# A change to a kernel

A Trainium2 kernel in raw Bass. Each change is traced through the code before it is run; then its result is given, and at the end why.

## The kernel

This version passes the check below. Parts that the changes do not touch are left out, as marked.

~~~python
import concourse.bass as bass
from concourse import mybir
from contextlib import ExitStack
def build_gnn(nc, x, src, dst, etype, wc, wn, bias0, self_w, self_b, rel_w, rel_b, ln1_w, ln1_b, w1, b1, w2, b2,
              ln2_w, ln2_b, out):
    fp32, fp16, i32 = mybir.dt.float32, mybir.dt.float16, mybir.dt.int32
    ALU, ACT, AX = mybir.AluOpType, mybir.ActivationFunctionType, mybir.AxisListType
    N, D = x.shape
    E = src.shape[0]
    R = rel_w.shape[0]
    F = w1.shape[1]
    P = 128
    EPS = 1e-5
    BR = 125
    NB = N // BR
    KD, KF = D // P, F // P
    EP = 125
    EC = E // EP
# ... lines 19 to 23 left out
    PAIR = 2 * P
    NP = (E + NB * (PAIR - 1)) // PAIR
    T = 2 * NP
    DONE = [NP * (j + 1) // NB for j in range(NB)]
    assert T % 8 == 0 and T % 4 == 0
    RING = 10
    BATCH = 8
    WIDE = 96
    assert NP <= WIDE and 4 * WIDE <= 512
    SORTS = -(-EC // BATCH)
    ONEHOTS = T // BATCH
    REP = 8
# ... lines 36 to 43 left out
    EARLY = 2
    ALPHA_IN = [b - EARLY for b in range(NB)]
# ... lines 46 to 49 left out
    RANK_B = [1, 2, 3, 4, 6, 7, 9, 11, 12]
    KEYS_B = [86, 88]
# ... lines 52 to 58 left out
    LISTS_C = NP + 1
# ... lines 60 to 84 left out
    W2_ORDER = [j for s in range(NP + 40) for j, f in w2_at(s) if f == KF - 1]
    W1_ORDER = [u for s in range(NP + 40) for u in w1_at(s)]
    W1_AT = {u: n for n, u in enumerate(W1_ORDER)}
    W2_AT = {j: n for n, j in enumerate(W2_ORDER)}
    assert W2_ORDER == list(range(NB))
    SPLIT_C = [2, 6, 10, 14]
    NORM_AT = {("h1", j): j for j in range(NB)}
    for s in range(NP + 40):
        for j in slots_at(s, -1):
# ... lines 94 to 103 stand in the diff
        TRU["x1", j] = len(TRU)
    MMU_A, MMU_B, MMU_S, MMU_C = NB, 2 * NB, 2 * NB + NB * R, 2 * NB + NB * (R + 1)
    AHEAD = 3
    SELF_IN = [j - AHEAD for j in range(NB)]
    beta_table = nc.dram_tensor("beta_table", [N, 2 * D], fp16, kind="Internal").ap()
    message_table = nc.dram_tensor("message_table", [N, R * 2 * D], fp16, kind="Internal").ap()
    tables = [beta_table, message_table.rearrange("n (r d) -> (n r) d", r=R)]
    ctx = ExitStack()
    with ctx:
        def sb(name, shape, dt=fp32):
            return ctx.enter_context(nc.sbuf_tensor(name, shape, dt))
        def ps(name, shape, dt=fp32):
            return ctx.enter_context(nc.psum_tensor(name, shape, dt))
        def sem(name):
            return ctx.enter_context(nc.semaphore(name))
        def words(shape, dt):
# ... lines 120 to 122 left out
            return -(-(n * (2 if dt == fp16 else 4)) // 32) * 8
        def zone(name, *uses):
            got, most = [], 0
            for use in uses:
                with ExitStack() as stack:
                    got += [stack.enter_context(nc.sbuf_tensor(n, s, d)) for n, s, d in use]
                most = max(most, sum(words(s, d) for _, s, d in use))
            sb(name, [P, most])
            return got
        CW = D + 2
# ... lines 133 to 139 stand in the diff
        ACC = [ACC0, ACC1]
        def h1T(j, part):
            return ACC0[:, j, :].bitcast(fp16)[:, part * KD * BR:(part + 1) * KD * BR]
        REL_W, wn_raw, wc_raw, WN_P, p2_rep, W1_P, W2_P = zone(
            "zone_weights", [("REL_W", [P, R, 2, KD, D], fp16)],
            [("wn_raw", [P, KD, D], fp32), ("wc_raw", [P, KD, D], fp32), ("WN_P", [P, 2, KD, D], fp16),
             ("p2_rep", [EP, EC, REP], fp16)],
            [("W1_P", [P, 2, KD, F], fp16), ("W2_P", [P, 2, KF, D], fp16)])
        SELF_W, beta_out, bias_raw, xq = zone("zone_self", [("SELF_W", [P, 2, KD, D], fp16)],
                                    [("beta_out", [P, 3, 2 * D], fp16), ("bias_raw", [R + 2, D], fp32)], [("xq", [P, 4, D], fp32)])
        raws = [sb("raw", [P, KD * D]), raw1, raw2]
        h0T, msg_out, GP, gl = zone("zone_h0T", [("h0T", [P, 2, NB, KD * BR], fp16)],
                                    [("msg_out", [P, 2, R, 2 * D], fp16)],
                                    [("GP", [P, 2, 2, KF, 2 * BR], fp16), ("gl", [P, 4, 2 * BR], fp32)])
        WC_P, h1, xT = zone("zone_h1", [("WC_P", [P, 2, KD, D], fp16)],
                                 [("h1", [P, 2, D], fp32)],
# ... lines 156 to 177 stand in the diff
        ln1_sb = sb("ln1_sb", [P, 2, KD])
        junk = sb("junk", [P, KF])
        b1_sum = sb("b1_sum", [P, 1])
        ident = sb("ident", [P, P])
        iota16 = sb("iota16", [P, PAIR], fp16)
        iota_f = sb("iota_f", [P, P])
        index_p = sb("index_p", [P, 1])
        zeros16 = sb("zeros16", [P, 4 * WIDE], fp16)
        ones16 = sb("ones16", [P, P], fp16)
        upper16 = sb("upper16", [P, P], fp16)
        twos = sb("twos", [P, P])
        sel_at = sb("sel_at", [P, 2])
        last = sb("last", [EP, NB + 1], fp16)
        counts16 = sb("counts16", [EP, NB], fp16)
        total_i = sb("total_i", [P, NB], i32)
# ... lines 193 to 199 stand in the diff
        tp = sb("tp", [P, NT])
        bsq = sb("bsq", [R + 2, 1])
        t_f = sb("t_f", [P, NT])
        t_q = sb("t_q", [P, NT], i32)
        s_e = sb("s_e", [P, 2, NT], i32)
        s_i = sb("s_i", [P, 2, NT], i32)
        S = s_i[:, 0, :].bitcast(fp32)
# ... lines 207 to 218 left out
        perm_ps = ps("perm_ps", [P, 512])
        mm = [ps(f"mm{n}", [P, 512]) for n in range(2)]
        tr = ps("tr", [P, 512])
        edges_in = sem("edges_in")
        x_in = [sem(f"x_in{c}") for c in range(2)]
        wn_in, wc_in, bias_in, small_in, ln_in = (sem(n) for n in ("wn_in", "wc_in", "bias_in", "small_in", "ln_in"))
# ... lines 225 to 231 stand in the diff
        sums_made, scales_made = sem("sums_made"), sem("scales_made")
        mean0, var0, pow0, rstd0 = (sem(n) for n in ("mean0", "var0", "pow0", "rstd0"))
        var_ready, rstd_made = sem("var_ready"), sem("rstd_made")
        sums0 = sem("sums0")
# ... lines 236 to 241 left out
        sorted_ = sem("sorted")
        lists_ready, perm_free = sem("lists_ready"), sem("perm_free")
# ... lines 244 to 267 left out
        def _(sp):
            for n, e in enumerate((src, dst, etype)):
                for lo, hi in ((0, 112), (112, EP)):
                    sp.dma_start(edges[lo:hi, n, :], e[lo * EC:hi * EC].rearrange("(p j) -> p j", j=EC)
# ... lines 272 to 307 left out
            for j in range(NB):
                sp.wait_ge(keys_made, 1)
# ... lines 310 to 318 left out
                if j == NB - 2:
                    sp.wait_ge(sorted_, 2)
                    for v, to in ((ln1_w, LN1W), (ln1_b, LN1B), (ln2_w, LN2W), (b2, B2), (ln2_b, LN2B)):
                        sp.dma_start(to[:, :], v.partition_broadcast(P)).then_inc(ln_in, 16)
# ... lines 323 to 325 left out
            for j in range(NB):
                sp.wait_ge(keys_made, 2)
                at = sp.value_load(ids[0:1, 1, j:j + 1], min_val=0, max_val=NB - 1)
                sp.wait_ge(y_ready, j + 1)
                for lo, hi in SPLITS:
                    sp.dma_start(outb[lo:hi, bass.ds(at, 1), :], ob[lo:hi, j % 2, :].unsqueeze(1)
# ... lines 332 to 335 left out
        def _(pool):
# ... lines 337 to 340 left out
                nc.gpsimd.tensor_tensor(rstd[0:BR, s:s + 1], var[0:BR, s:s + 1], minus_half[0:BR, 0:1], ALU.pow
                                        ).then_inc(rstd_made, 1)
            nc.gpsimd.iota(iota_f[:, :], [[1, P]], base=0, channel_multiplier=0, allow_small_or_imprecise_dtypes=True)
            nc.gpsimd.iota(index_p[:, :], [[0, 1]], base=0, channel_multiplier=1, allow_small_or_imprecise_dtypes=True
# ... lines 345 to 350 stand in the diff
            nc.gpsimd.memset(tp[:, :], 0.0).then_inc(consts, 1)
            for c, (a, b) in enumerate(XCUT):
                pool.wait_ge(var0, c + 1)
                nc.gpsimd.tensor_tensor(lnsum[0:BR, 3, a:b], lnsum[0:BR, 2, a:b], minus_half[0:BR, 0:b - a], ALU.pow
                                        ).then_inc(pow0, 1)
            pool.wait_ge(placed, 1)
            for b in range(NB):
                nc.gpsimd.memset(ACC0[0:BR, b, :], 0.0).then_inc(acc_clear, 1)
            for l in range(2):
                pool.wait_ge(lists_ready, l + 1)
# ... lines 361 to 366 left out
                def gather(t):
                    n = l * T + t
# ... lines 369 to 375 left out
                for i in range(NP + (TAIL, 40)[l]):
                    for t in range(2 * (i + LEAD), min(2 * (i + LEAD) + 2, T)):
# ... lines 378 to 384 left out
        def _(act):
            steps = [0]
            def done(ins):
                ins.then_inc(act_step, 1)
                steps[0] += 1
                act.wait_ge(act_step, steps[0])
            def square_sum(of, to):
                return nc.scalar.activation(of, of, ACT.Square, accum_out=to)
            def seg_scales(l, n):
# ... lines 394 to 396 left out
                for c in range(min(BY_ACT[l][n], EC - n * BATCH)):
                    col = n * BATCH + c
                    ins = nc.scalar.activation(paid[0:EP, n % 2, c, 1, :], tileh[0:EP, c, :], ACT.Copy,
                                               scale=pay2[:, l, col:col + 1])
                ins.then_inc(paid_2, 1)
            def reps(l):
                act.wait_ge(reps_wanted, l + 1)
                nc.scalar.copy(p1_rep[:, :, :], p116[:, :].unsqueeze(2).to_broadcast([EP, EC, REP])
# ... lines 405 to 446 left out
            def raw_sum(n, to):
                q = RAWS[n]
                act.wait_ge(raw_in[q], 16 * (RAW_USE[n] + 1))
                square_sum(raws[q][:, :], to).then_inc(raw_free[q], 1)
            for n in range(SORTS):
# ... lines 452 to 471 left out
                if n == SUMS_A[R]:
                    act.wait_ge(raw_free[0], R + 1)
                    act.sem_inc(sums_made, 1)
                if n == SCALE_B + 4:
                    act.wait_ge(scales_made, 2)
                    nc.scalar.activation(BIAS[0:R + 2, :], bias_raw[:, :], ACT.Copy, scale=K[0:R + 2, K_BIAS:K_BIAS + 1]
# ... lines 478 to 483 stand in the diff
                nc.scalar.activation(h1T(j, 0), tr[:, 0:KD * BR], ACT.Copy, scale=HS).then_inc(hT_high, 1)
            for i in range(NP + TAIL):
                if i in SPLIT_B:
                    q = SPLIT_B.index(i)
# ... lines 488 to 493 left out
                            act.wait_ge(beta_stored[s], 32 * len(range(s, NB, 3)))
                    act.wait_ge(raw_in[RAWS[n]], 16 * (RAW_USE[n] + 1))
                    to = REL_W[:, q, 0] if q < R else SELF_W[:, 0]
                    nc.scalar.activation(to, raws[RAWS[n]][:, :].rearrange("p (k n) -> p k n", k=KD), ACT.Copy,
# ... lines 498 to 503 stand in the diff
                    if n == 13:
                        act.wait_ge(raw_free[0], RAW_USE[n] + 1)
                        act.sem_inc(sums_made, 1)
                if i == 22:
                    act.wait_ge(raw_free[1], 1)
                    act.wait_ge(raw_free[2], 1)
                if 22 <= i < 22 + NB:
                    nc.scalar.activation(ACC1[0:BR, i - 22, :], zeros16[0:BR, 0:1].to_broadcast([BR, CW]), ACT.Copy
                                         ).then_inc(acc_clear, 1)
                for j in slots_at(i, LAG):
                    act.wait_ge(rstd_made, j + 1)
                    if j >= 2:
                        act.wait_ge(tr_ready, TRU["h1", j - 2] + 1)
# ... lines 517 to 533 left out
            def self_sum(j):
# ... lines 535 to 539 left out
                act.sem_inc(mm_free, 1)
            for j in range(AHEAD):
                self_sum(j)
            for i in range(NP + 40):
# ... lines 544 to 546 left out
                if i in SPLIT_C:
# ... lines 548 to 554 left out
                    if q < 2:
                        to, k = W1_P[:, 0, 2 * h:2 * h + 2], W1C
                        ins = nc.scalar.activation(to, raw[:, :].rearrange("p (k n) -> p k n", k=2), ACT.Copy,
                                                   scale=S[:, k:k + 1])
                    else:
                        to, k = W2_P[:, 0, 4 * h:4 * h + 4], W2C
                        ins = nc.scalar.activation(to, raw[:, :].rearrange("p (k n) -> p k n", k=4), ACT.Copy,
                                                   scale=S[:, k:k + 1])
                    ins.then_inc(w_high, 1)
                for j in slots_at(i, TRANS + 1):
                    g, a = GROUP_OF[j]
                    act.wait_ge(tr_ready, TRU["x1", j] + 1)
                    if g >= 2 and a == 0:
                        act.wait_ge(mm_ready, MMU_C + W1_AT[g - 2, KF - 1] + 1)
                    nc.scalar.activation(xT[:, g % 2, 0, :, a * BR:(a + 1) * BR],
                                         tr[:, 0:KD * BR].rearrange("p (k n) -> p k n", k=KD), ACT.Copy,
# ... lines 571 to 585 left out
        def _(dve):
            steps = [0]
            def mark(ins):
                ins.then_inc(dve_step, 1)
                steps[0] += 1
                return steps[0]
            def settle():
                dve.wait_ge(dve_step, steps[0])
            def done(ins):
                mark(ins)
                settle()
            V = nc.vector
            def rank_blocks(l):
                seg, other = edges[:, l, :], edges[:, 1 - l, :]
                mark(V.tensor_scalar(ia[:, :], seg, MAGIC, None, ALU.mult))
                V.tensor_scalar(p116[:, :], other, 1.0, None, ALU.add).then_inc(reps_wanted, 1)
                settle()
                done(V.tensor_scalar(ib[:, :], ia[:, :], SHIFT, None, ALU.logical_shift_right))
                done(V.tensor_copy(blk16[:, :], ib[:, :]))
                mark(V.scalar_tensor_tensor(out=segf[:, :], in0=blk16[:, :], scalar=float(-BR), in1=seg, op0=ALU.mult,
                                            op1=ALU.add))
            def rank_masks(l):
                settle()
                for k in range(NB):
                    mark(V.tensor_scalar(mask[l][:, k, :], blk16[:, :], float(k), None, ALU.is_equal))
                if l == 0:
                    done(V.tensor_scalar(pay2[:, l, :], segf[:, :], 1.0, None, ALU.add))
                    mark(V.tensor_copy(p2_rep[:, :, :], pay2[:, l, :].unsqueeze(2).to_broadcast([EP, EC, REP])))
                else:
                    done(V.scalar_tensor_tensor(out=pay2[:, l, :], in0=edges[:, 2, :], scalar=float(1 << TYPE_AT),
                                                in1=segf[:, :], op0=ALU.mult, op1=ALU.add))
                    mark(V.tensor_scalar(pay2[:, l, :], pay2[:, l, :], 1.0, None, ALU.add))
                settle()
            def rank_scan(l):
                done(V.tensor_tensor_scan(seen[l][:, :, :].rearrange("p k j -> p (k j)"),
                                          ones16[0:EP, 0:1].to_broadcast([EP, NB * EC]),
                                          mask[l][:, :, :].rearrange("p k j -> p (k j)"), 0.0, ALU.mult, ALU.add))
                done(V.tensor_copy(last[:, 1:NB + 1], seen[l][:, :, EC - 1]))
                V.tensor_tensor(counts16[:, :], last[:, 1:NB + 1], last[:, 0:NB], ALU.subtract).then_inc(counts_made, 1)
            def rank_order(l):
                dve.wait_ge(tr_ready, TRU[f"rank{l}"] + 1)
                below, total = tr[0:EP, 0:NB], tr[:, NB:2 * NB]
                n, v, at = npairs[:, l, :], order[:, l, :], start[:, l, :]
                done(V.tensor_scalar(total_i[:, :], total, float(PAIR - 1), None, ALU.add))
                done(V.tensor_scalar(total_i[:, :], total_i[:, :], 8, None, ALU.logical_shift_right))
                done(V.tensor_copy(n, total_i[:, :]))
                done(V.scalar_tensor_tensor(out=v, in0=n, scalar=16.0, in1=iota_f[:, 0:NB], op0=ALU.mult, op1=ALU.add))
                others = [P, NB, NB]
                done(V.tensor_tensor(less[:, :, :], v.unsqueeze(1).to_broadcast(others),
                                     v.unsqueeze(2).to_broadcast(others), ALU.is_lt))
                done(V.tensor_tensor(lessn[:, :, :], less[:, :, :], n.unsqueeze(1).to_broadcast(others), ALU.mult))
                done(V.tensor_reduce(at, lessn[:, :, :], AX.X, ALU.add))
                done(V.scalar_tensor_tensor(out=place_at[0:EP, l, :], in0=at[0:EP], scalar=float(PAIR), in1=below,
                                            op0=ALU.mult, op1=ALU.add))
                V.sem_inc(tr_free, 1)
                done(V.scalar_tensor_tensor(out=place_at[0:EP, l, :], in0=place_at[0:EP, l, :], scalar=-1.0,
                                            in1=last[:, 0:NB], op0=ALU.add, op1=ALU.subtract))
            def rank_places(l, ks):
                for k in ks:
                    mark(V.scalar_tensor_tensor(out=place[l][:, k, :], in0=seen[l][:, k, :],
                                                scalar=place_at[0:EP, l, k:k + 1], in1=mask[l][:, k, :], op0=ALU.add,
                                                op1=ALU.mult))
            def rank_sum(l):
                settle()
                p = place[l]
                done(V.tensor_tensor(p[:, 0:5, :], p[:, 0:5, :], p[:, 5:10, :], ALU.add))
                done(V.tensor_tensor(p[:, 5:7, :], p[:, 0:2, :], p[:, 2:4, :], ALU.add))
                done(V.tensor_tensor(p[:, 7, :], p[:, 5, :], p[:, 6, :], ALU.add))
                done(V.tensor_tensor(ia[:, :], p[:, 7, :], p[:, 4, :], ALU.add))
                if l == 0:
                    V.sem_inc(placed, 1)
# ... lines 657 to 672 stand in the diff
                done(V.tensor_tensor(lessn[0:1, :, :], less[0:1, :, :],
                                     iota_f[0:1, 0:NB].unsqueeze(1).to_broadcast([1, NB, NB]), ALU.mult))
                done(V.tensor_reduce(ids_f[:, l, :], lessn[0:1, :, :], AX.X, ALU.add))
                done(V.tensor_copy(ids[:, l, :], ids_f[:, l, :]))
                if l:
                    done(V.tensor_tensor(lessn[0:1, :, :], less[0:1, :, :],
                                         slot[0:1, 0, :].unsqueeze(1).to_broadcast([1, NB, NB]), ALU.mult))
                    done(V.tensor_reduce(ids_f[:, 2, :], lessn[0:1, :, :], AX.X, ALU.add))
                    done(V.tensor_copy(ids[:, 2, :], ids_f[:, 2, :]))
                V.sem_inc(keys_made, 1)
            def sort_onehots(l, n):
                cols = min(BATCH, EC - n * BATCH)
                c = slice(n * BATCH, n * BATCH + cols)
                b = n % 2
                def wide(rep, width):
                    return rep[:, c, :].unsqueeze(2).to_broadcast([EP, cols, width // REP, REP])
                def numbers(width):
                    return iota16[0:EP, 0:width].rearrange("p (a r) -> p a r", r=REP).unsqueeze(1).to_broadcast(
                        [EP, cols, width // REP, REP])
                def made(t):
                    return t.rearrange("p c (a r) -> p c a r", r=REP)
                if n >= 2:
# ... lines 695 to 700 stand in the diff
                    dve.wait_ge(paid_1, l * SORTS + n)
                    if ACT_PAID[l * SORTS + n]:
                        dve.wait_ge(paid_2, ACT_PAID[l * SORTS + n])
                V.tensor_tensor(tiles, numbers(WIDE), wide(tile_rep, WIDE), ALU.is_equal).then_inc(tile_made, 1)
                dve.wait_ge(tile_made, l * SORTS + n + 1)
                a = BY_ACT[l][n]
                if cols > a:
                    V.tensor_tensor(made(paid[0:EP, b, a:cols, 1, :]), tiles[:, a:], wide(p2_rep, WIDE)[:, a:], ALU.mult)
                V.tensor_tensor(made(paid[0:EP, b, 0:cols, 0, :]), tiles, wide(p1_rep, WIDE), ALU.mult
                                ).then_inc(paid_1, 1)
            def sorted_lists():
                by_pair = perm_ps[:, 0:4 * WIDE].rearrange("p (f h w) -> p h w f", f=2, h=2)
                return by_pair[:, 0, 0:NP, :], by_pair[:, 1, 0:NP, :]
            def pairs_of(tiles):
                return tiles.rearrange("p (w f) -> p w f", f=2)
            def lists(l):
                dve.wait_ge(sorted_, l + 1)
                p1, p2 = sorted_lists()
                if l == 0:
                    done(V.tensor_scalar(pairs_of(gidx[:, 0, :]), p1, -1.0, 0.0, ALU.add, ALU.max))
                    V.sem_inc(lists_ready, 1)
                else:
                    done(V.tensor_scalar(pairs_of(pay_i[:, 2, :]), p1, -1.0, 0.0, ALU.add, ALU.max))
                    mark(V.tensor_scalar(pay_i[:, 2, :], pay_i[:, 2, :], R, None, ALU.mult))
                    done(V.tensor_copy(pairs_of(pay_i[:, 0, :]), p2))
                    mark(V.tensor_scalar(pay_i[:, 1, :], pay_i[:, 0, :], TYPE_AT, None, ALU.logical_shift_right))
                    done(V.tensor_scalar(pay_i[:, 0, :], pay_i[:, 0, :], 2 ** TYPE_AT - 1, None, ALU.bitwise_and))
# ... lines 728 to 743 stand in the diff
            key_regs = [dve.alloc_register(f"key{u}") for u in range(4)]
            keys = [None] * 4
            def add_pair(l, i):
                if i % 4 == 0:
                    dve.load(key_regs, key_row[0:1, l, i:i + 4])
                    keys[:] = [dve.snap(r, min_val=0, max_val=NB - 1) for r in key_regs]
                n = l * NP + i
                dve.wait_ge(tile_done, 2 * (n + 1))
                dve.wait_ge(added, n)
                a = ACC[l][0:BR, bass.ds(keys[i % 4], 1), 0:D + 1]
                V.tensor_tensor(a, a, pair[n % 2][0:BR, 0:D + 1].unsqueeze(1), ALU.add).then_inc(added, 1)
# ... lines 755 to 758 left out
            def moments(of, s):
                done(V.bn_stats(stats[0:BR, s, :], of))
                done(V.bn_aggr(mv[0:BR, s, :], stats[0:BR, s, :]))
                mark(V.tensor_scalar(negmu[0:BR, s:s + 1], mv[0:BR, s, 0:1], -1.0, None, ALU.mult))
                V.tensor_scalar(var[0:BR, s:s + 1], mv[0:BR, s, 1:2], EPS, None, ALU.add).then_inc(var_ready, 1)
            def scales(a, b, name):
                dve.wait_ge(tr_ready, TRU[name] + 1)
                w = slice(a, b)
                done(V.tensor_copy(t_f[:, w], tr[:, 32:32 + b - a]))
                V.sem_inc(tr_free, 1)
# ... lines 769 to 771 left out
                done(V.tensor_scalar(t_q[:, w], t_f[:, w].bitcast(i32), 24, None, ALU.logical_shift_right))
                mark(V.tensor_scalar(s_e[:, 0, w], t_q[:, w], -1, 205, ALU.mult, ALU.add))
# ... lines 774 to 780 left out
            V.sem_inc(cleared, 1)
            dve.wait_ge(consts, 2)
            mark(V.tensor_scalar(upper16[:, :], iota_f[:, :], index_p[:, 0:1], None, ALU.is_gt))
            mark(V.tensor_scalar(ident[:, :], iota_f[:, :], index_p[:, 0:1], None, ALU.is_equal))
            done(V.tensor_scalar(sel_at[:, 0:1], index_p[:, :], 32.0, -32.0, ALU.is_ge, ALU.mult))
            done(V.tensor_tensor(sel_at[:, 1:2], sel_at[:, 0:1], index_p[:, :], ALU.add))
            done(V.tensor_scalar(SEL[:, :, :], iota16[:, 0:R + 2].unsqueeze(2).to_broadcast([P, R + 2, BR]),
                                 sel_at[:, 1:2], HS, ALU.is_equal, ALU.mult))
            V.sem_inc(cleared, 1)
# ... lines 790 to 794 left out
            scales(WN, WC, "scale_a")
            done(V.tensor_scalar(const(K_WN), RS[:, WN:WN + 1], 32.0, None, ALU.mult))
            V.sem_inc(scales_made, 1)
# ... lines 798 to 815 left out
            rank_tiles(0)
# ... lines 817 to 826 left out
            def weight_low(n, of, to, high, k):
                dve.wait_ge(w_high, n)
                return V.scalar_tensor_tensor(out=to, in0=of, scalar=S[0:to.shape[0], k:k + 1], in1=high, op0=ALU.mult,
                                              op1=ALU.subtract)
            for n in range(SORTS):
# ... lines 832 to 845 left out
                if n == SCALE_B:
                    dve.wait_ge(sums_made, 2)
                    done(V.tensor_scalar(tp[:, SELF:SELF + 1], tp[:, SELF:SELF + 1], float(KD + 1), None, ALU.add))
                    V.scalar_tensor_tensor(out=tp[0:R + 2, WC:W1C], in0=ident[0:R + 2, 0:R + 2], scalar=bsq[:, :],
                                           in1=tp[0:R + 2, WC:W1C], op0=ALU.mult, op1=ALU.add).then_inc(sums_made, 1)
                if n == SCALE_B + 3:
                    scales(WC, W1C, "scale_b")
                    mark(V.tensor_scalar(const(K_WC), RS[:, WC:WC + 1], 1.0 / HS, None, ALU.mult))
                    done(V.tensor_reduce(const(K_MIN), S[:, REL:SELF], AX.X, ALU.min))
                    mark(V.tensor_scalar(const(K_SELF), RS[:, SELF:SELF + 1], 1.0 / HS, None, ALU.mult))
                    mark(V.tensor_scalar(K[:, K_REL:K_REL + R], RS[:, REL:SELF], const(K_MIN), TO_TABLE, ALU.mult,
                                         ALU.mult))
                    done(V.reciprocal(const(K_MSG), const(K_MIN)))
                    mark(V.tensor_scalar(const(K_MSG), const(K_MSG), 32.0, None, ALU.mult))
                    done(V.tensor_tensor(sq6[:, :], S[0:R + 2, WC:W1C], ident[0:R + 2, 0:R + 2], ALU.mult))
                    done(V.tensor_reduce(K[0:R + 2, K_BIAS:K_BIAS + 1], sq6[:, :], AX.X, ALU.add))
                    V.sem_inc(scales_made, 1)
            def add_alpha(b):
                u = MMU_A + b
                dve.wait_ge(mm_ready, u + 1)
# ... lines 866 to 880 stand in the diff
            for i in range(NP + TAIL):
                if i % 4 == 0 and 4 <= i < NP - 4:
                    onehots(0, i // 4 + 1)
                for b in range(EARLY, NB):
                    if ALPHA_IN[b] + 1 == i:
                        add_alpha(b)
                if i < NP:
                    add_pair(0, i)
                for j in slots_at(i, -1):
# ... lines 890 to 897 left out
                    done(V.scalar_tensor_tensor(out=a.unsqueeze(1), in0=a.unsqueeze(1), scalar=inv[0:BR, j:j + 1],
# ... lines 899 to 902 left out
                    V.tensor_copy(XA[0:BR, at, :], a.unsqueeze(1)).then_inc(x_kept, 1)
                for q in range(R + 1):
                    if SPLIT_B[q] + 1 == i:
                        to = REL_W[:, q] if q < R else SELF_W[:, :]
                        n = 5 + q
                        weight_low(4 + q, raws[RAWS[n]][:, :].rearrange("p (k n) -> p k n", k=KD), to[:, 1],
                                   to[:, 0], REL + q).then_inc(w_low, 1)
                        dve.wait_ge(w_low, 4 + q)
                        V.sem_inc(raw_free[RAWS[n]], 1)
                if i == SELF_PLUS:
                    dve.wait_ge(raw_in[RAWS[5 + R]], 16 * (RAW_USE[5 + R] + 1))
                    for k in range(KD):
                        d = raws[RAWS[5 + R]][:, k * D + k * P:k * D + (k + 1) * P]
                        ins = V.tensor_tensor(d, d, ident[:, :], ALU.add)
                        if k == KD - 1:
                            ins.then_inc(self_plus, 1)
                        else:
                            mark(ins)
                if i == RANK_B[0]:
                    rank_blocks(1)
                if i == RANK_B[1]:
                    rank_masks(1)
                if i == RANK_B[2]:
                    rank_scan(1)
                if i == RANK_B[4]:
                    rank_order(1)
                if i == RANK_B[5]:
                    rank_places(1, range(5))
                if i == RANK_B[6]:
                    rank_places(1, range(5, NB))
                if i == RANK_B[7]:
# ... lines 934 to 945 stand in the diff
                    settle()
                    V.tensor_tensor(tp[:, W1C:W1C + 1], tp[:, W1C:W1C + 1], b1_sum[:, :], ALU.add).then_inc(sums_made, 1)
                if i == SCALE_C:
                    scales(W1C, NT, "scale_c")
                    mark(V.tensor_scalar(const(K_X), S[:, LNW:LNW + 1], 2.0 ** -5, None, ALU.mult))
                    done(V.tensor_tensor(const(K_PRE), RS[:, LNW:LNW + 1], RS[:, W1C:W1C + 1], ALU.mult))
                    mark(V.tensor_scalar(const(K_PRE), const(K_PRE), 2.0 ** 5, None, ALU.mult))
# ... lines 953 to 956 left out
                    V.sem_inc(scales_made, 1)
                for j in slots_at(i, TRANS + 1):
                    dve.wait_ge(hT_high, j + 1)
                    V.scalar_tensor_tensor(out=h1T(j, 1), in0=tr[:, 0:KD * BR], scalar=HS, in1=h1T(j, 0), op0=ALU.mult,
                                           op1=ALU.subtract).then_inc(hT_low, 1)
                    dve.wait_ge(hT_low, j + 1)
                    V.sem_inc(tr_free, 1)
                if i == LISTS_C:
                    lists(1)
                    seg_reps(1)
# ... lines 967 to 969 left out
                for j, m in units_at(i):
# ... lines 971 to 977 left out
                    V.sem_inc(mm_free, 1)
# ... lines 979 to 982 left out
            def second_norm(j):
                dve.wait_ge(w2_ready, j + 1)
                done(V.scalar_tensor_tensor(out=xq[0:BR, j % 4, :], in0=perm_ps[0:BR, :],
                                            scalar=K[0:BR, K_OUT:K_OUT + 1], in1=xq[0:BR, j % 4, :], op0=ALU.mult,
                                            op1=ALU.add))
                V.sem_inc(w2_free, 1)
                v = xq[0:BR, j % 4, :]
                moments(v, 2 + j % 2)
                mark(V.scalar_tensor_tensor(out=v, in0=v, scalar=mv[0:BR, 2 + j % 2, 0:1], in1=LN2W[0:BR, :],
                                            op0=ALU.subtract, op1=ALU.mult))
            def output(j):
# ... lines 994 to 999 left out
                done(V.scalar_tensor_tensor(out=v, in0=v, scalar=rstd[0:BR, 2 + j % 2:3 + j % 2], in1=LN2B[0:BR, :],
                                            op0=ALU.mult, op1=ALU.add))
                V.tensor_tensor(ob[0:BR, j % 2, :].unsqueeze(1), v.unsqueeze(1), XA[0:BR, at, :], ALU.add
                                ).then_inc(y_ready, 1)
            for i in range(NP + 40):
                if i % 4 == 0 and 4 <= i < NP - 4:
# ... lines 1006 to 1013 left out
                if i < NP:
                    add_pair(1, i)
                for j in slots_at(i, -1):
                    dve.wait_ge(added, NP + DONE[j])
# ... lines 1018 to 1025 left out
                    done(V.scalar_tensor_tensor(out=v.unsqueeze(1), in0=ACC1[0:BR, j, 0:D].unsqueeze(1),
# ... lines 1027 to 1029 left out
                    mark(V.scalar_tensor_tensor(out=v, in0=v, scalar=mv[0:BR, j % 2, 0:1], in1=LN1W[0:BR, :],
                                                op0=ALU.subtract, op1=ALU.mult))
                for j in slots_at(i, LAG):
# ... lines 1033 to 1035 left out
                    V.scalar_tensor_tensor(out=v, in0=v, scalar=rstd[0:BR, j % 2:j % 2 + 1], in1=LN1B[0:BR, :],
                                           op0=ALU.mult, op1=ALU.add).then_inc(x1_made, 1)
                for q in range(4):
                    if SPLIT_C[q] + 1 == i:
                        n = 14 + q
                        h = q % 2
                        k, of, col = ((2, W1_P, W1C), (4, W2_P, W2C))[q // 2]
                        weight_low(9 + q, raws[0][:, :].rearrange("p (k n) -> p k n", k=k),
                                   of[:, 1, k * h:k * h + k], of[:, 0, k * h:k * h + k], col).then_inc(w_low, 1)
                        dve.wait_ge(w_low, 9 + q)
                        V.sem_inc(raw_free[0], 1)
                for j in slots_at(i, TRANS + 1):
                    g, a = GROUP_OF[j]
                    dve.wait_ge(xT_high, j + 1)
                    V.scalar_tensor_tensor(out=xT[:, g % 2, 1, :, a * BR:(a + 1) * BR],
                                           in0=tr[:, 0:KD * BR].rearrange("p (k n) -> p k n", k=KD),
# ... lines 1052 to 1054 left out
                    V.sem_inc(tr_free, 1)
                    done(V.tensor_tensor(xq[0:BR, j % 4, :], xq[0:BR, j % 4, :], B2[0:BR, :], ALU.add))
# ... lines 1057 to 1061 left out
        def _(pe):
            def mul(*a, **k):
                return nc.tensor.matmul(*a, **k)
            def tr_bank(name):
                pe.wait_ge(tr_free, TRU[name])
                return tr
# ... lines 1068 to 1071 left out
            def rank_totals(l):
                pe.wait_ge(counts_made, l + 1)
                bank = tr_bank(f"rank{l}")
                mul(bank[0:EP, 0:NB], upper16[0:EP, 0:EP], counts16[:, :], start=True, stop=True)
                mul(bank[:, NB:2 * NB], ones16[0:EP, :], counts16[:, :], start=True, stop=True).then_inc(tr_ready, 1)
            def scale_sums(a, b, name, made):
# ... lines 1078 to 1083 stand in the diff
                pe.wait_ge(paid_1, l * SORTS + n + 1)
                if ACT_PAID[l * SORTS + n + 1]:
                    pe.wait_ge(paid_2, ACT_PAID[l * SORTS + n + 1])
                if n == 0:
                    if l:
                        pe.wait_ge(perm_free, l)
                    whole_bank(True)
                for c in range(min(BATCH, EC - n * BATCH)):
                    col = n * BATCH + c
                    for half in range(2):
                        ins = mul(perm_ps[:, half * 2 * WIDE:(half + 1) * 2 * WIDE],
                                  plain[0:EP, n % 2, c, half * P:(half + 1) * P],
                                  paid[0:EP, n % 2, c, :, :].rearrange("p h t -> p (h t)"), start=False, stop=False)
                if n == SORTS - 1:
                    ins = whole_bank(False)
                ins.then_inc(sorted_ if n == SORTS - 1 else sort_used, 1)
            def three_terms(bank, left, right, ks, first, last_):
                for k in ks:
                    high, low = left(0, k), left(1, k)
                    ins = mul(bank, high, right(0, k), start=(first and k == ks[0]), stop=False)
                    mul(bank, high, right(1, k), start=False, stop=False)
                    ins = mul(bank, low, right(0, k), start=False, stop=(last_ and k == ks[-1]))
# ... lines 1106 to 1112 left out
            scale_sums(WN, WC, "scale_a", 1)
            for n in range(SORTS):
                sort_columns(0, n)
                for b in range(NB):
                    if TR_IN[b] == n:
# ... lines 1118 to 1120 left out
                        for k in range(KD):
                            ins = nc.tensor.transpose(pair[b % 2][:, k * BR:(k + 1) * BR],
                                                      H0[0:BR, b, k * P:(k + 1) * P], ident[0:BR, 0:BR])
# ... lines 1124 to 1131 left out
                if n == SCALE_B + 1:
                    scale_sums(WC, W1C, "scale_b", 3)
            pe.wait_ge(beta_low, NB)
            pe.wait_ge(h0T_low, NB)
            pe.sem_inc(mm_free, NB)
            def gather_pair(l, i):
                n = l * NP + i
# ... lines 1139 to 1141 left out
                bank = pair[n % 2][0:BR, :]
                for half in range(2):
# ... lines 1144 to 1146 left out
                    mul(bank[:, 0:D], ones_of, rows[:, t % RING, 0:D], start=(half == 0), stop=False)
                    mul(bank[:, 0:D], ones_of, rows[:, t % RING, D:2 * D], start=False, stop=(half == 1))
                    mul(bank[:, D:D + 1], ones_of, ones16[:, 0:1], start=(half == 0), stop=(half == 1)
                        ).then_inc(tile_done, 1)
            def alpha(b):
                pe.wait_ge(w_low, 2)
                u = MMU_A + b
                bank = mm_bank(u)[0:BR, :]
                three_terms(bank, of_h0(b), lambda part, k: WC_P[:, part, k, :], range(KD), True, False)
# ... lines 1156 to 1162 stand in the diff
                    gather_pair(0, i)
                for b in range(NB):
                    if ALPHA_IN[b] == i:
                        alpha(b)
                if i == RANK_B[3]:
# ... lines 1168 to 1173 stand in the diff
                    for k in range(KD):
                        ins = nc.tensor.transpose(bank[:, k * BR:(k + 1) * BR], h1[0:BR, j % 2, k * P:(k + 1) * P],
                                                  ident[0:BR, 0:BR])
                    ins.then_inc(tr_ready, 1)
                for j, h in halves_at(i):
# ... lines 1179 to 1182 left out
                    if part == 0:
                        bank = mm_bank(u)
                        if j == 0:
                            pe.wait_ge(w_low, 4 + m)
                    bank = mm[u % 2][0:BR, :]
                    right = lambda part_, k, m=m: REL_W[:, m, part_, k, :]
                    three_terms(bank, of_h1(j), right, [0, 1] if part == 0 else [2, 3], part == 0, False)
                    if part == 1:
                        mul(bank, SEL[:, m + 1, :], BIAS[:, :], start=False, stop=True).then_inc(mm_ready, 1)
                if i - 3 in SORT_OF:
                    sort_columns(1, SORT_OF[i - 3])
            def self_unit(j):
# ... lines 1195 to 1197 left out
                bank = mm_bank(u)[0:BR, :]
                three_terms(bank, of_h1(j), lambda part, k: SELF_W[:, part, k, :], range(KD), True, False)
                mul(bank, SEL[:, R + 1, :], BIAS[:, :], start=False, stop=True).then_inc(mm_ready, 1)
            for j in range(AHEAD):
                self_unit(j)
            for i in range(NP + 40):
                if i < NP:
# ... lines 1205 to 1208 left out
                for j in slots_at(i, TRANS):
                    pe.wait_ge(x1_made, j + 1)
                    bank = tr_bank(("x1", j))
                    for k in range(KD):
                        ins = nc.tensor.transpose(bank[:, k * BR:(k + 1) * BR], xq[0:BR, j % 4, k * P:(k + 1) * P],
                                                  ident[0:BR, 0:BR])
                    ins.then_inc(tr_ready, 1)
                for g, f in w1_at(i):
# ... lines 1217 to 1222 left out
                    bank = mm_bank(u)[:, 0:nodes]
                    for k in range(KD):
                        high, low = (W1_P[:, part, k, f * P:(f + 1) * P] for part in range(2))
                        xh, xl = (xT[:, g % 2, part, k, 0:nodes] for part in range(2))
                        mul(bank, high, xh, start=(k == 0), stop=False)
                        mul(bank, high, xl, start=False, stop=False)
                        ins = mul(bank, low, xh, start=False, stop=(k == KD - 1))
                    ins.then_inc(mm_ready, 1)
                for j, f in w2_at(i):
                    g, a = GROUP_OF[j]
                    if f == 0:
                        if j:
                            pe.wait_ge(w2_free, j)
                        else:
                            pe.wait_ge(perm_free, 2)
# ... lines 1238 to 1241 left out
                    bank = perm_ps[0:BR, :]
# ... lines 1243 to 1266 left out
~~~

## The check

Each version is built for the chip and then run in the instruction-level simulator with its race detector on. The run must end, and the outputs must be finite and agree with the reference within bounds. A version can fail by a data race, a semaphore race, a deadlock, NaN or inf, wrong values, a read of memory that it has not written, or a refusal by the build. The simulator fills memory that was never written with NaN and refuses most reads of bytes that still belong to an earlier tile.

## Change 1, to the kernel above

~~~diff
--- before.py
+++ after.py
@@ -94,10 +94,12 @@
             NORM_AT["x1", j] = len(NORM_AT)
         for j in out_at(s):
             NORM_AT["y", j] = len(NORM_AT)
-    TRU = {"rank0": 0, "scale_a": 1, "scale_b": 2, "rank1": 3}
+    TRU = {"rank0": 0, "scale_a": 1, "scale_b": 2, ("keys", 0): 3, "rank1": 4}
     for s in range(NP + TAIL):
         if s == SCALE_C:
             TRU["scale_c"] = len(TRU)
+        if s == KEYS_B[0] + 1:
+            TRU["keys", 1] = len(TRU)
         for j in slots_at(s, TRANS):
             TRU["h1", j] = len(TRU)
     for j in range(NB):
@@ -133,7 +135,7 @@
         XA = sb("XA", [P, NB, D])
         def rank_scratch(l):
             return [(f"mask{l}", [EP, NB, EC], fp16), (f"seen{l}", [EP, NB, EC], fp16),
-                    (f"place{l}", [EP, NB, EC], fp32), ("reach0", [1, NP, NB], fp16)]
+                    (f"place{l}", [EP, NB, EC], fp32)]
         ACC0, mask0, seen0, place0 = zone("zone_acc0", [("ACC0", [P, NB, CW], fp32)], rank_scratch(0)[:3])
         ACC1, H0, raw1, raw2 = zone("zone_acc1", [("ACC1", [P, NB, CW], fp32)], [("H0", [P, NB, D], fp32)],
                                     [("raw1", [P, KD * D], fp32), ("raw2", [P, KD * D], fp32)])
@@ -156,22 +158,21 @@
                                  [("xT", [P, 2, 2, KD, 2 * BR], fp16)])
         rows = sb("rows", [P, RING, 2 * D], fp16)
         onehot = sb("onehot", [P, 2, BATCH, P], fp16)
-        plain, tileh, paid, LN1W, LN1B, LN2W, B2, LN2B, ob, mask1, seen1, place1, reach0 = zone(
+        plain, tileh, paid, LN1W, LN1B, LN2W, B2, LN2B, ob, mask1, seen1, place1 = zone(
             "zone_sort", [("plain", [P, 2, BATCH, PAIR], fp16), ("tileh", [P, BATCH, WIDE], fp16),
                           ("paid", [P, 2, BATCH, 2, WIDE], fp16)],
             [("LN1W", [P, D], fp32), ("LN1B", [P, D], fp32), ("LN2W", [P, D], fp32), ("B2", [P, D], fp32),
              ("LN2B", [P, D], fp32), ("ob", [P, 2, D], fp32)], rank_scratch(1))
         row_rep, tile_rep, p1_rep = (sb(n, [EP, EC, REP], fp16) for n in ("row_rep", "tile_rep", "p1_rep"))
-        edges, pay_i, reach1 = zone("zone_edges", [("edges", [EP, 3, EC], i32)], [("pay_i", [P, 3, T], i32)],
-                                    [("reach1", [1, NP, NB], fp16)])
+        edges, pay_i = zone("zone_edges", [("edges", [EP, 3, EC], i32)], [("pay_i", [P, 3, T], i32)])
+        reach = sb("reach", [P, NB])
         ia, ib = (sb(n, [EP, EC], i32) for n in ("ia", "ib"))
         segf = sb("segf", [EP, EC])
         pay2 = sb("pay2", [EP, 2, EC])
         blk16, p116 = (sb(n, [EP, EC], fp16) for n in ("blk16", "p116"))
         gidx = sb("gidx", [P, 2, T], i32)
         seg_rep = sb("seg_rep", [P, T, REP], fp16)
-        mask, seen, place, reach = ([a, b] for a, b in (
-            (mask0, mask1), (seen0, seen1), (place0, place1), (reach0, reach1)))
+        mask, seen, place = ([a, b] for a, b in ((mask0, mask1), (seen0, seen1), (place0, place1)))
         BIAS = sb("BIAS", [P, D], fp16)
         SEL = sb("SEL", [P, R + 2, BR], fp16)
         b1_sb = sb("b1_sb", [P, KF])
@@ -193,7 +194,8 @@
         npairs, order, slot, start, place_at, ends = (sb(n, [P, 2, NB]) for n in (
             "npairs", "order", "slot", "start", "place_at", "ends"))
         less, lessn = (sb(n, [P, NB, NB], d) for n, d in (("less", fp16), ("lessn", fp32)))
-        key_f = sb("key_f", [1, NP])
+        key_f = sb("key_f", [NP, 1])
+        iota_1 = sb("iota_1", [P, P], fp16)
         key_row = sb("key_row", [1, 2, NP], i32)
         ids_f = sb("ids_f", [1, 4, NB])
         ids = sb("ids", [1, 4, NB], i32)
@@ -225,7 +227,8 @@
         raw_in, raw_free = ([sem(f"{n}{q}") for q in range(3)] for n in ("raw_in", "raw_free"))
         consts, cleared = sem("consts"), sem("cleared")
         dve_step, act_step = sem("dve_step"), sem("act_step")
-        keys_made, placed = sem("keys_made"), sem("placed")
+        keys_made, placed, keys_found = sem("keys_made"), sem("placed"), sem("keys_found")
+        seg_reps_made, rows_found, rows_copied = sem("seg_reps_made"), sem("rows_found"), sem("rows_copied")
         counts_made = sem("counts_made")
         tr_ready, tr_free = sem("tr_ready"), sem("tr_free")
         mm_ready, mm_free = sem("mm_ready"), sem("mm_free")
@@ -345,6 +348,7 @@
                            ).then_inc(consts, 1)
             nc.gpsimd.iota(iota16[:, :], [[1, PAIR]], base=0, channel_multiplier=0,
                            allow_small_or_imprecise_dtypes=True)
+            nc.gpsimd.iota(iota_1[:, :], [[1, P]], base=1, channel_multiplier=0, allow_small_or_imprecise_dtypes=True)
             nc.gpsimd.memset(ones16[:, :], 1.0)
             nc.gpsimd.memset(twos[:, :], 2.0)
             nc.gpsimd.memset(minus_half[:, :], -0.5)
@@ -478,6 +482,12 @@
                                          ).then_inc(w_high, 1)
                     nc.scalar.activation(WC_P[:, 0], wc_raw[:, :, :], ACT.Copy, scale=S[:, WC:WC + 1]
                                          ).then_inc(w_high, 1)
+            act.wait_ge(lists_ready, 1)
+            nc.scalar.copy(seg_rep[:, :, :].rearrange("p (w f) r -> p w f r", f=2),
+                           perm_ps[:, 0:4 * WIDE].rearrange("p (f h w) -> p h w f", f=2, h=2)[:, 1, 0:NP, :]
+                           .unsqueeze(3).to_broadcast([P, NP, 2, REP])).then_inc(seg_reps_made, 1)
+            act.wait_ge(seg_reps_made, 1)
+            act.sem_inc(perm_free, 1)
             def transposed(j):
                 act.wait_ge(tr_ready, TRU["h1", j] + 1)
                 act.wait_ge(x_kept, j + 1)
@@ -498,6 +508,11 @@
                                          scale=S[:, REL + q:REL + q + 1]).then_inc(w_high, 1)
                 if i == RANK_B[0] + 2:
                     reps(1)
+                if i == RANK_B[8] + 1:
+                    act.wait_ge(rows_found, 1)
+                    for to, of in ((row_rep, ia), (tile_rep, ib)):
+                        nc.scalar.copy(to[:, :, :], of[:, :].unsqueeze(2).to_broadcast([EP, EC, REP])
+                                       ).then_inc(rows_copied, 1)
                 if i in SUMS_C:
                     n = 10 + SUMS_C.index(i)
                     raw_sum(n, lnsum[:, n - 10, 0:1])
@@ -657,16 +672,21 @@
             def rank_rows(l):
                 mark(V.tensor_scalar(ib[:, :], ia[:, :], 8, None, ALU.logical_shift_right))
                 done(V.tensor_scalar(ia[:, :], ia[:, :], PAIR - 1, None, ALU.bitwise_and))
-                mark(V.tensor_copy(row_rep[:, :, :], ia[:, :].unsqueeze(2).to_broadcast([EP, EC, REP])))
+                if l:
+                    V.sem_inc(rows_found, 1)
+                else:
+                    mark(V.tensor_copy(row_rep[:, :, :], ia[:, :].unsqueeze(2).to_broadcast([EP, EC, REP])))
             def rank_tiles(l):
                 done(V.tensor_copy(tile_rep[:, :, :], ib[:, :].unsqueeze(2).to_broadcast([EP, EC, REP])))
             def rank_keys(l):
                 done(V.tensor_reduce(slot[:, l, :], less[:, :, :], AX.X, ALU.add))
                 done(V.tensor_tensor(ends[:, l, :], start[:, l, :], npairs[:, l, :], ALU.add))
-                done(V.tensor_tensor(reach[l][:, :, :], ends[0:1, l, :].unsqueeze(1).to_broadcast([1, NP, NB]),
-                                     iota_f[0:1, 0:NP].unsqueeze(2).to_broadcast([1, NP, NB]), ALU.is_le))
-                done(V.tensor_reduce(key_f[:, :], reach[l][:, :, :], AX.X, ALU.add))
-                done(V.tensor_scalar(key_row[:, l, :], key_f[:, :], float(NB - 1), None, ALU.min))
+                done(V.tensor_scalar(reach[:, :], ends[:, l, :], index_p[:, 0:1], None, ALU.is_le))
+                V.tensor_reduce(key_f[:, :], reach[0:NP, :], AX.X, ALU.add).then_inc(keys_found, 1)
+            def key_rows(l):
+                dve.wait_ge(tr_ready, TRU["keys", l] + 1)
+                done(V.tensor_scalar(key_row[:, l, :], tr[0:1, 0:NP], float(NB - 1), None, ALU.min))
+                V.sem_inc(tr_free, 1)
             def rank_ids(l):
                 done(V.tensor_tensor(less[0:1, :, :], slot[0:1, l, :].unsqueeze(1).to_broadcast([1, NB, NB]),
                                      iota_f[0:1, 0:NB].unsqueeze(2).to_broadcast([1, NB, NB]), ALU.is_equal))
@@ -695,6 +715,7 @@
                     dve.wait_ge(sort_used, l * (SORTS - 1) + n - 1)
                 if n == 0:
                     dve.wait_ge(reps_made, l + 1)
+                    dve.wait_ge(rows_copied, 2 * l)
                 tiles = made(tileh[0:EP, 0:cols, :])
                 V.tensor_tensor(made(plain[0:EP, b, 0:cols, :]), numbers(PAIR), wide(row_rep, PAIR), ALU.is_equal)
                 if l * SORTS + n >= 1:
@@ -728,16 +749,15 @@
                     done(V.tensor_tensor(gidx[:, 1, :], pay_i[:, 2, :], pay_i[:, 1, :], ALU.add))
                     V.sem_inc(lists_ready, 1)
             def seg_reps(l):
-                of = pairs_of(pay_i[:, 0, :]) if l else sorted_lists()[1]
-                done(V.tensor_scalar(seg_rep[:, :, :].rearrange("p (w f) r -> p w f r", f=2),
-                                     of.unsqueeze(3).to_broadcast([P, NP, 2, REP]), -1.0, None, ALU.add))
+                done(V.tensor_copy(seg_rep[:, :, :].rearrange("p (w f) r -> p w f r", f=2),
+                                   pairs_of(pay_i[:, 0, :]).unsqueeze(3).to_broadcast([P, NP, 2, REP])))
                 V.sem_inc(perm_free, 1)
             def onehots(l, q):
                 n = l * ONEHOTS + q
                 if n >= 2:
                     dve.wait_ge(tile_done, BATCH * (n - 1))
                 V.tensor_tensor(onehot[:, n % 2].rearrange("p c (a r) -> p c a r", r=REP),
-                                iota16[:, 0:P].rearrange("p (a r) -> p a r", r=REP).unsqueeze(1).to_broadcast(
+                                iota_1[:, :].rearrange("p (a r) -> p a r", r=REP).unsqueeze(1).to_broadcast(
                                     [P, BATCH, P // REP, REP]),
                                 seg_rep[:, q * BATCH:(q + 1) * BATCH, :].unsqueeze(2).to_broadcast(
                                     [P, BATCH, P // REP, REP]), ALU.is_equal).then_inc(onehot_made, 1)
@@ -866,15 +886,16 @@
                 V.scalar_tensor_tensor(out=XA[0:BR, b, :], in0=mm[u % 2][0:BR, :], scalar=K[0:BR, K_WC:K_WC + 1],
                                        in1=XA[0:BR, b, :], op0=ALU.mult, op1=ALU.add).then_inc(mm_free, 1)
             weight_low(3, wc_raw[:, :, :], WC_P[:, 1], WC_P[:, 0], WC).then_inc(w_low, 1)
+            rank_keys(0)
             lists(0)
             V.scalar_tensor_tensor(out=BIAS[32:32 + R + 2, :], in0=bias_raw[:, :],
                                    scalar=K[0:R + 2, K_BIAS:K_BIAS + 1], in1=BIAS[0:R + 2, :], op0=ALU.mult,
                                    op1=ALU.subtract).then_inc(w_low, 1)
-            seg_reps(0)
+            rank_ids(0)
+            dve.wait_ge(seg_reps_made, 1)
             onehots(0, 0)
+            key_rows(0)
             add_alpha(0)
-            rank_keys(0)
-            rank_ids(0)
             add_alpha(1)
             onehots(0, 1)
             dve.wait_ge(acc_clear, NB)
@@ -934,12 +955,12 @@
                     rank_sum(1)
                 if i == RANK_B[8]:
                     rank_rows(1)
-                if i == RANK_B[8] + 2:
-                    rank_tiles(1)
                 if i == KEYS_B[0]:
                     rank_keys(1)
                 if i == KEYS_B[1]:
                     rank_ids(1)
+                if i == KEYS_B[0] + 2:
+                    key_rows(1)
                 if i == SCALE_C - 1:
                     dve.wait_ge(sums_made, 4)
                     mark(V.tensor_tensor(tp[:, W1C:W2C + 1], lnsum[:, 0:4:2, 0], lnsum[:, 1:4:2, 0], ALU.add))
@@ -1078,6 +1099,10 @@
                 pe.wait_ge(sums_made, made)
                 bank = tr_bank(name)
                 mul(bank[:, 32:32 + b - a], twos[:, :], tp[:, a:b], start=True, stop=True).then_inc(tr_ready, 1)
+            def keys_across(l):
+                pe.wait_ge(keys_found, l + 1)
+                bank = tr_bank(("keys", l))
+                mul(bank[0:1, 0:NP], key_f[:, :], ident[0:NP, 0:NP], start=True, stop=True).then_inc(tr_ready, 1)
             def whole_bank(first):
                 return mul(perm_ps[:, 0:4 * WIDE], zeros16[:, 0:P], zeros16[:, :], start=first, stop=not first)
             def sort_columns(l, n):
@@ -1156,7 +1181,9 @@
                 if b == 0:
                     pe.wait_ge(w_low, 3)
                 mul(bank, SEL[:, 0, :], BIAS[:, :], start=False, stop=True).then_inc(mm_ready, 1)
-            for b in range(EARLY):
+            alpha(0)
+            keys_across(0)
+            for b in range(1, EARLY):
                 alpha(b)
             for i in range(NP + TAIL):
                 if i < NP:
@@ -1168,6 +1195,8 @@
                     rank_totals(1)
                 if i == SCALE_C:
                     scale_sums(W1C, NT, "scale_c", 5)
+                if i == KEYS_B[0] + 1:
+                    keys_across(1)
                 for j in slots_at(i, TRANS):
                     pe.wait_ge(h1_made, j + 1)
                     bank = tr_bank(("h1", j))
~~~

### Trace

1. The hunks in order.
- TRU: `("keys", 0)` becomes 3, `rank1` 4, and `("keys", 1)` comes at s = 87, after `scale_c` and before `h1` in a slot.
- Buffers: `reach0` and `reach1` leave `zone_sort` and `zone_edges`. New are `reach` [P, NB] and `iota_1` [P, P] fp16; `key_f` becomes [NP, 1].
- Semaphores: `keys_found`, `seg_reps_made`, `rows_found`, `rows_copied`.
- Pool: an iota with base 1.
- ACT: the first `seg_rep` from `perm_ps` with the `perm_free` increment, then `row_rep`/`tile_rep` for l = 1 at i = 13.
- DVE: `rank_rows`, `rank_keys`, `key_rows`, `sort_onehots`, `seg_reps`, `onehots`, and a reordered block around `lists(0)`.
- PE: `keys_across`, after `alpha(0)` and at i = 87.

2. Sizes. `p[:, 0:5]` plus `p[:, 5:10]` gives NB = 10. NP is a multiple of 4 and at most 96; E is not printed. `LISTS_C = NP + 1` and `KEYS_B = [86, 88]` fit NP = 88 (EC = 160). For that size `key_f` falls from 352 to 32 bytes per partition, while `reach` adds 64 and `iota_1` 256, so net growth is 0. `zone_sort` keeps its largest use, 8192 + 1536 + 6144 = 15872 bytes, against 12800 for the new scratch. Space closes.

3. Do the units on bank `tr` stay in step? PE issues rank0, scale_a, scale_b, then `keys_across(0)` waiting for `tr_free` 3, then rank1 at i = 6 waiting for 4. DVE frees in the order rank_order(0), scales, scales, `key_rows(0)`. `key_rows(0)` waits for `tr_ready` 4, settles, and then increments `tr_free`. The counts agree.

4. Can `keys_across(0)` deadlock? PE runs `alpha(0)` first, which needs `w_low` 2 and 3. DVE gives the third with the BIAS instruction, before `key_rows(0)`. `keys_found` comes from `rank_keys(0)`, earlier still. `alpha(0)` needs no `add_alpha`, as `mm_free` was raised by NB beforehand. DVE's wait in `key_rows(0)` is met.

5. The second key unit. DVE raises `keys_found` to 2 at i = 86, PE multiplies at 87, and DVE reads at 88. PE's order within an iteration is gather, scale_c, keys, transposes, as in TRU. Could a transpose at 87 wait for `key_rows(1)` while DVE at 88 waits in `add_pair(0, 88)` for PE's next gather? That needs NP > 88 and a slot at 87. With NP = 88, `if i < NP` skips `add_pair` at 88 and DVE reaches `key_rows(1)`. The lines that fix E and TRANS are left out; nothing printed shows the cycle. Earlier `h1` units were freed by DVE at 87 or before.

6. Values of the keys. `ends` is needed on NP partitions now. `total = tr[:, NB:2 * NB]` comes from `ones16[0:EP, :]`, which has 128 columns, so `npairs`, `order`, `less` and `start` are written on 128 partitions. Partition i holds `ends <= i` through `index_p`, and the reduction over X gives the old count. The matmul with `key_f` [88, 1] as stationary and `ident[0:88, 0:88]` as moving gives [1, 88]; whole numbers up to 10 are exact. Then `min` with 9. Unwritten rows are never read.

7. Does anything overwrite `less` or `key_f` too soon? `rank_ids(0)` rewrites `less[0:1]` after `rank_keys(0)` has settled its reduction of `less`. `key_f` is rewritten at i = 86, after `key_rows(0)` waited for PE's read of it. `keys_made` now rises before `key_row` exists, but the printed readers of `keys_made` on SP load `ids`, and `key_row` is loaded only by DVE in `add_pair`, after `key_rows` has settled.

8. The ACT copy of `perm_ps`. `lists(0)` waits for `sorted_` 1 and settles its read before `lists_ready`, so PE's writes are ordered before ACT and DVE no longer reads the bank. The Trainium skill's PSUM page makes two engines in one bank and quadrant an error even for reads; that ordering separates them. PE's next write waits for `perm_free` 1, raised after ACT waits for its own copy. ScalarE may read PSUM. Pattern: 128 partitions, then 88, 2, 8, with the broadcast innermost; the output is contiguous fp16.

9. Can `perm_free` 1 be met by the wrong engine? The other increment is `seg_reps(1)`, behind `sorted_` 2, which PE produces only after passing the wait for 1. The order is forced.

10. Numbering of segments. The payload is segment + 1, and empty slots hold 0. Formerly 1 was subtracted and the result compared with 0 to 127; now 1 to 128 is compared with the raw payload. Empty 0 matches nothing. For l = 1 the masked `pay_i[:, 0, :]` is also segment + 1, at most 125. All are exact in fp16. `iota_1` is written by Pool before the `tp` memset that raises `consts`, and DVE waits for `consts` 2 early.

11. `seg_rep` ownership. DVE waits for `seg_reps_made` 1 before `onehots(0, 0)`. `seg_reps(1)` follows on DVE behind every one-hot of list 0, which the settles in `lists(1)` cover. ACT never writes it again.

12. `row_rep` and `tile_rep` on ACT. `rank_rows(1)` marks `ib`, then `done` on `ia` settles both, then `rows_found` rises. No later printed line writes `ia` or `ib`. Are the old readers of `row_rep` finished? The last `sort_onehots(0)` raised `paid_1`, PE waited for it before `sorted_`, and DVE waited for `sorted_` in `lists(0)`. `sort_onehots(1, 0)` waits for `rows_copied` 2, both copies; for l = 0 the wait is for 0. ACT at i = 13 needs only DVE i = 12. Integer inputs up to 255 pass the fp32 engine and fit fp16; the Trainium skill does not list an input dtype limit for ScalarE here.

13. Weighing. Every moved write has a wait between it and its reader, and the removed aliases of `reach` lift the reason for the old order. The riskiest new access is ACT's read of `perm_ps`, closed by `lists_ready` before and `perm_free` after. The residual doubt is the `tr` order near i = 87, which depends on lines left out. The forecast is that it passes.

Verdict before the run: it passes the check (chance of passing: 82 in 100).

### Result

The version passed the check. It also gave the right result on a Trainium2 chip.

## Why change 1 passed

A near version failed with a data race:

~~~text
PsumBankConflict: PSUM bank conflict (core 0): DVE READ(perm_ps) and the earlier Activation READ(perm_ps) both use PSUM bank 4, partitions 0-31, and nothing orders them: the earlier instruction is Activation instruction #136 and engine DVE is only synchronized with Activation instructions through #135.
Prior Instruction I-2654 : ACT TensorCopy wait:S[sorted]>=1 out=[dt.float16@seg_rep_set:[[1472, 128], [1, 1472]]] in=[dt.float32@perm_ps_set+96:[[512, 128], [1, 92], [192, 2], [0, 8]]]  update:S[seg_reps_made]++1
[cut]
~~~

From that version to this one:

~~~diff
--- before.py
+++ after.py
@@ -483,8 +483,10 @@
                     nc.scalar.activation(WC_P[:, 0], wc_raw[:, :, :], ACT.Copy, scale=S[:, WC:WC + 1]
                                          ).then_inc(w_high, 1)
-            act.wait_ge(sorted_, 1)
+            act.wait_ge(lists_ready, 1)
             nc.scalar.copy(seg_rep[:, :, :].rearrange("p (w f) r -> p w f r", f=2),
                            perm_ps[:, 0:4 * WIDE].rearrange("p (f h w) -> p h w f", f=2, h=2)[:, 1, 0:NP, :]
                            .unsqueeze(3).to_broadcast([P, NP, 2, REP])).then_inc(seg_reps_made, 1)
+            act.wait_ge(seg_reps_made, 1)
+            act.sem_inc(perm_free, 1)
             def transposed(j):
                 act.wait_ge(tr_ready, TRU["h1", j] + 1)
@@ -750,5 +752,4 @@
                 done(V.tensor_copy(seg_rep[:, :, :].rearrange("p (w f) r -> p w f r", f=2),
                                    pairs_of(pay_i[:, 0, :]).unsqueeze(3).to_broadcast([P, NP, 2, REP])))
-                V.sem_inc(seg_reps_made, 1)
                 V.sem_inc(perm_free, 1)
             def onehots(l, q):
~~~

The easiest place to break is the ACT copy that now builds the first `seg_rep` from `perm_ps`, while DVE reads the same bank in `lists(0)`. The line that keeps them apart is `act.wait_ge(lists_ready, 1)`. `lists(0)` reads inside `done(...)`, which settles, and only then runs `V.sem_inc(lists_ready, 1)`, so ACT starts after the DVE read has completed.

The near version had `act.wait_ge(sorted_, 1)` there. `lists(0)` also starts on `dve.wait_ge(sorted_, l + 1)`, so both engines read after PE's sort with nothing between them. The message names bank 4, partitions 0-31, Activation `I-2654` waiting on `S[sorted]>=1`, and a DVE read. The DVE instruction is not named; it is likely the `gidx` read in `lists(0)`.

The message gives the rule: two reads by different engines in one bank and quadrant conflict unless ordered. The Trainium skill's PSUM page agrees, counting ScalarE-read with VectorE-read as a collision per bank and 32-partition quadrant. The near version on a chip: not run.

PE's next write waits for `perm_free` 1, which ACT raises after `act.wait_ge(seg_reps_made, 1)`, so the copy has finished by then.

The trace in hindsight. Step 8 decided it and names the right line. The message's `[1, 92]` and row of 1472 give NP = 92 and T = 184, hence EC 169 or 170.

- Step 2, "fit NP = 88 (EC = 160)", is false. `key_f` falls from 384 padded bytes to 32, so the net is 32 bytes less, not 0. "12800" is 13520 or 13600 before padding, still under 15872.
- Step 3, "rank1 at i = 6", is false: `rank_totals(1)` stands under `if i == RANK_B[3]`, which is 4; 6 is where DVE runs `rank_order(1)`. The order of the units is unchanged.
- Step 5, "`if i < NP` skips `add_pair` at 88", is false: 88 < 92, so it runs.
- Step 6, "[88, 1]", "ident[0:88, 0:88]" and "[1, 88]": 92 for each 88.
- Step 8, "88, 2, 8": 92, 2, 8.

Step 5 also rested on left-out lines; the pass settles that the feared cycle near i = 87 does not occur.

To carry over. When a change moves a PSUM read to another engine, check that one of the two readers waits for the other's completed read and not just for the producer, because two engines reading one bank and quadrant also collide.
